# First version of a fused cross-attention plus top-1 expert FFN kernel: hand-scheduled five-engine software pipeline over the batch in raw Bass

A Trainium2 kernel in raw Bass, reviewed for correctness before it was run.

## The reference

~~~python
import numpy as np
import jax
import jax.numpy as jnp
def _softmax(x, axis=-1):
    return jax.nn.softmax(x, axis=axis)
def _gelu(x):
    return jax.nn.gelu(x, approximate=True)
def _silu(x):
    return jax.nn.silu(x)
def _sigmoid(x):
    return jax.nn.sigmoid(x)
def _layernorm(x, axis=-1, eps=1e-05):
    m = jnp.mean(x, axis=axis, keepdims=True)
    v = jnp.var(x, axis=axis, keepdims=True)
    return (x - m) / jnp.sqrt(v + eps)
def _scatter_add(tgt, idx, src, axis=0):
    return tgt.at[idx].add(src)
def _segment_sum(src, seg, n):
    return jax.ops.segment_sum(src, seg, n)
kernel_name = 'mk_xattn_ffn_d1_seqx_r8_addac0'
def setup_inputs(seed: int=0):
    np.random.seed(seed)
    _w = jnp.asarray
    def _rec_inputs():
        import jax
        import jax.numpy as jnp
        _rk = jax.random.key(seed)
        x = -0.0002928 + 1 * jax.random.normal(jax.random.fold_in(_rk, 1), (16, 256, 128), jnp.float32)
        _lenS = 256 - jax.random.randint(jax.random.fold_in(_rk, 7), (16,), 0, max(1, 256 // 4) + 1, jnp.int32)
        _lenS2 = 64 - jax.random.randint(jax.random.fold_in(_rk, 8), (16,), 0, max(1, 64 // 4) + 1, jnp.int32)
        _ctx_1024P = jax.random.normal(jax.random.fold_in(_rk, 11), (16, 16, 128), jnp.float32)
        _ctx_1024c = jax.random.dirichlet(jax.random.fold_in(_rk, 511), 0.3 * jnp.ones((16,), jnp.float32), (16, 64))
        _ctx_1024t = jnp.einsum('bsk,bkd->bsd', _ctx_1024c, _ctx_1024P)
        _ctx_1024t = _ctx_1024t * jax.lax.rsqrt(jnp.mean(jnp.square(_ctx_1024t)) + 1e-12) * 0.953939
        ctx_1024 = -1.39393e-06 + 0.999914 * (_ctx_1024t + 0.3 * jax.random.normal(jax.random.fold_in(_rk, 611), (16, 64, 128), jnp.float32))
        return (x, ctx_1024)
    x, ctx_1024 = _rec_inputs()
    def _L0_xattn_setup():
        import jax, jax.numpy as jnp
        import numpy as np
        EMBED_DIM = 128
        NUM_HEADS = 16
        HEAD_DIM = EMBED_DIM // NUM_HEADS
        B, NQ, K = (2, 256, 256)
        key = jax.random.key(seed)
        ks = jax.random.split(key, 11)
        s = 1.0 / np.sqrt(EMBED_DIM)
        return {'Q_input': jax.random.normal(ks[0], (B, NQ, EMBED_DIM), jnp.float32), 'K_input': jax.random.normal(ks[1], (B, K, EMBED_DIM), jnp.float32), 'V_input': jax.random.normal(ks[2], (B, K, EMBED_DIM), jnp.float32), 'Wq': jax.random.normal(ks[3], (EMBED_DIM, EMBED_DIM), jnp.float32) * s, 'bq': jnp.zeros((EMBED_DIM,), jnp.float32), 'Wk': jax.random.normal(ks[4], (EMBED_DIM, EMBED_DIM), jnp.float32) * s, 'bk': jnp.zeros((EMBED_DIM,), jnp.float32), 'Wv': jax.random.normal(ks[5], (EMBED_DIM, EMBED_DIM), jnp.float32) * s, 'bv': jnp.zeros((EMBED_DIM,), jnp.float32), 'Wo': jax.random.normal(ks[6], (EMBED_DIM, EMBED_DIM), jnp.float32) * s, 'bo': jnp.zeros((EMBED_DIM,), jnp.float32)}
    _L0_xattn_all = _L0_xattn_setup()
    _L0_xattn_in = {k: v for k, v in _L0_xattn_all.items() if k in ('Wq', 'bq', 'Wk', 'bk', 'Wv', 'bv', 'Wo', 'bo')}
    del _L0_xattn_all
    def _L0_ffn_setup():
        import jax, jax.numpy as jnp
        import numpy as np
        D_MODEL = 128
        D_FF = 512
        NUM_EXPERTS = 8
        B, N = (16, 128)
        key = jax.random.key(seed)
        ks = jax.random.split(key, 7)
        s_in = 1.0 / np.sqrt(D_MODEL)
        s_ff = 1.0 / np.sqrt(D_FF)
        return {'x': jax.random.normal(ks[0], (B, N, D_MODEL), dtype=jnp.float32), 'Wr': jax.random.uniform(ks[1], (D_MODEL, NUM_EXPERTS), jnp.float32, -s_in, s_in), 'br': jax.random.uniform(ks[2], (NUM_EXPERTS,), jnp.float32, -s_in, s_in), 'W1': jax.random.uniform(ks[3], (NUM_EXPERTS, D_MODEL, D_FF), jnp.float32, -s_in, s_in), 'b1': jax.random.uniform(ks[4], (NUM_EXPERTS, D_FF), jnp.float32, -s_in, s_in), 'W2': jax.random.uniform(ks[5], (NUM_EXPERTS, D_FF, D_MODEL), jnp.float32, -s_ff, s_ff), 'b2': jax.random.uniform(ks[6], (NUM_EXPERTS, D_MODEL), jnp.float32, -s_ff, s_ff)}
    _L0_ffn_all = _L0_ffn_setup()
    _L0_ffn_in = {k: v for k, v in _L0_ffn_all.items() if k in ('Wr', 'br', 'W1', 'b1', 'W2', 'b2')}
    del _L0_ffn_all
    return {'x': x, 'ctx_1024': ctx_1024, 'L0_xattn_Wq': _L0_xattn_in['Wq'], 'L0_xattn_bq': _L0_xattn_in['bq'], 'L0_xattn_Wk': _L0_xattn_in['Wk'], 'L0_xattn_bk': _L0_xattn_in['bk'], 'L0_xattn_Wv': _L0_xattn_in['Wv'], 'L0_xattn_bv': _L0_xattn_in['bv'], 'L0_xattn_Wo': _L0_xattn_in['Wo'], 'L0_xattn_bo': _L0_xattn_in['bo'], 'L0_ffn_Wr': _L0_ffn_in['Wr'], 'L0_ffn_br': _L0_ffn_in['br'], 'L0_ffn_W1': _L0_ffn_in['W1'], 'L0_ffn_b1': _L0_ffn_in['b1'], 'L0_ffn_W2': _L0_ffn_in['W2'], 'L0_ffn_b2': _L0_ffn_in['b2']}
def reference(x, ctx_1024, L0_xattn_Wq, L0_xattn_bq, L0_xattn_Wk, L0_xattn_bk, L0_xattn_Wv, L0_xattn_bv, L0_xattn_Wo, L0_xattn_bo, L0_ffn_Wr, L0_ffn_br, L0_ffn_W1, L0_ffn_b1, L0_ffn_W2, L0_ffn_b2):
    import jax
    import jax.numpy as jnp
    def _L0_xattn_ref(Q_input, K_input, V_input, Wq, bq, Wk, bk, Wv, bv, Wo, bo):
        import jax, jax.numpy as jnp
        import numpy as np
        EMBED_DIM = 128
        NUM_HEADS = 16
        HEAD_DIM = EMBED_DIM // NUM_HEADS
        B, NQ, K = (2, 256, 256)
        b, n_q, _ = Q_input.shape
        k = K_input.shape[1]
        Q = Q_input @ Wq.T + bq
        Kp = K_input @ Wk.T + bk
        V = V_input @ Wv.T + bv
        Q = Q.reshape(b, n_q, NUM_HEADS, HEAD_DIM).transpose(0, 2, 1, 3)
        Kp = Kp.reshape(b, k, NUM_HEADS, HEAD_DIM).transpose(0, 2, 1, 3)
        V = V.reshape(b, k, NUM_HEADS, HEAD_DIM).transpose(0, 2, 1, 3)
        scores = jnp.einsum('bhqd,bhkd->bhqk', Q, Kp) / jnp.sqrt(jnp.float32(HEAD_DIM))
        weights = jax.nn.softmax(scores, axis=-1)
        attn = jnp.einsum('bhqk,bhkd->bhqd', weights, V)
        attn = attn.transpose(0, 2, 1, 3).reshape(b, n_q, EMBED_DIM)
        return attn @ Wo.T + bo
    def _L0_ffn_ref(x, Wr, br, W1, b1, W2, b2):
        import jax, jax.numpy as jnp
        import numpy as np
        D_MODEL = 128
        D_FF = 512
        NUM_EXPERTS = 8
        B, N = (16, 128)
        scores = jnp.einsum('bh,he->be', x.mean(axis=1), Wr) + br
        top1 = jnp.argmax(scores, axis=-1)
        w1 = W1[top1]
        c1 = b1[top1]
        w2 = W2[top1]
        c2 = b2[top1]
        h = jax.nn.relu(jnp.einsum('bnh,bhf->bnf', x, w1) + c1[:, None, :])
        out = jnp.einsum('bnf,bfh->bnh', h, w2) + c2[:, None, :]
        return out
    x = x + _L0_xattn_ref(_layernorm(x, axis=-1), ctx_1024, ctx_1024, L0_xattn_Wq, L0_xattn_bq, L0_xattn_Wk, L0_xattn_bk, L0_xattn_Wv, L0_xattn_bv, L0_xattn_Wo, L0_xattn_bo)
    x = x + _L0_ffn_ref(_layernorm(x, axis=-1), L0_ffn_Wr, L0_ffn_br, L0_ffn_W1, L0_ffn_b1, L0_ffn_W2, L0_ffn_b2)
    return x
_drawn_inputs = setup_inputs
def setup_inputs(seed=0):
    import zlib
    import numpy as np
    out = dict(_drawn_inputs(seed))
    spreads = {'L0_xattn_bq': (0.0, 0.1),
     'L0_xattn_bk': (0.0, 0.8),
     'L0_xattn_bv': (0.0, 0.1),
     'L0_xattn_bo': (0.0, 0.1)}
    factors = {'L0_ffn_b1': 3.152}
    for name, (base, spread) in spreads.items():
        noise = np.random.default_rng([zlib.crc32(name.encode()), seed]).standard_normal(out[name].shape)
        drawn = base * np.exp(spread * noise) if base else spread * noise
        out[name] = jnp.asarray(drawn.astype(out[name].dtype))
    for name, factor in factors.items():
        out[name] = (out[name] * factor).astype(out[name].dtype)
    return out
~~~

## The kernel

A first version; none has passed the check yet.

The kernel runs layernorm, cross-attention, the second layernorm, routing and the selected expert's FFN for 16 batch items, with up to five items in flight across the engines. Scores use float32r matmuls on a three-part hi/lo split of Q and K stacked on 96 rows. Sixteen extra rows add the negated row maximum, so the exponentials come out already transposed for the PV product. Semaphores alone order the engines. Steps -1 to 4 and 15 to 18 are peeled, and a `Fori` loop covers steps 5 to 14.

~~~python
import numpy as np
import concourse.bass as bass
from concourse import mybir
from contextlib import ExitStack
F32 = mybir.dt.float32
F32R = mybir.dt.float32r
U32 = mybir.dt.uint32
ALU = mybir.AluOpType
ACT = mybir.ActivationFunctionType
AX_X = mybir.AxisListType.X
P = 128
HEADS = 16
HG = 4
GROUPS = HEADS // HG
PARTS = 3
EPS = 1e-5
_WIDTHS = [("ident", P), ("wq_t", P), ("wk_t", P), ("wv_t", P), ("wo_t", P), ("bv_row", P), ("bo_row", P),
           ("wr", 8), ("br_row", 8), ("bq_col", 1), ("bk_col", 1), ("k_mask", HG), ("v_mask", 64), ("head_sel", HEADS)]
COL = {}
_at = 0
for _name, _w in _WIDTHS:
    COL[_name] = (_at, _at + _w)
    _at += _w
CONST_W = _at
def xattn_moe_kernel(nc, x, ctx_t, consts, experts, out):
    B, TOK, D = x.shape
    KEYS = ctx_t.shape[2] // 2
    QT = TOK // P
    HD = D // HEADS
    FC = 4
    F = FC * P
    NE = experts.shape[0]
    GR = HG * HD
    SR = PARTS * GR
    MR = SR + HEADS
    GK = HG * KEYS
    PAIRS = HEADS // 2
    SCALE = 1.0 / float(np.sqrt(np.float32(HD)))
    assert D == P and QT == 2 and 2 * KEYS == P and SR == 96
    with ExitStack() as ctx:
        def sb(name, shape, dt=F32):
            return ctx.enter_context(nc.sbuf_tensor(name, shape, dt))
        def psum(name, shape):
            return ctx.enter_context(nc.psum_tensor(name, shape, F32))
        def sem(name):
            return ctx.enter_context(nc.semaphore(name))
        cst = sb("cst", [P, CONST_W])
        ctx_sb = sb("ctx_sb", [P, B, 2 * KEYS])
        x_sb = sb("x_sb", [P, B, QT, D])
        minus_half = sb("minus_half", [P, QT])
        stats1 = sb("stats1", [P, 2, QT, 6])
        mv1 = sb("mv1", [P, 2, QT, 2])
        rstd1 = sb("rstd1", [P, 2, QT, 1])
        ve1 = sb("ve1", [P, 2, QT, 1])
        stats2 = sb("stats2", [P, 2, QT, 6])
        mv2 = sb("mv2", [P, 2, QT, 2])
        rstd2 = sb("rstd2", [P, 2, QT, 1])
        ve2 = sb("ve2", [P, 2, QT, 1])
        xn1 = sb("xn1", [P, 2, QT, D])
        xn1_t = sb("xn1_t", [P, TOK])
        q_parts = sb("q_parts", [P, 2, PARTS, TOK], F32R)
        q_stack = sb("q_stack", [P, 2, GROUPS, TOK], F32R)
        k_parts = sb("k_parts", [P, PARTS, B * KEYS], F32R)
        k_stack = sb("k_stack", [SR, GROUPS, B * KEYS])
        k_diag = sb("k_diag", [P, 2, GROUPS * GK], F32R)
        v_sb = sb("v_sb", [P, B, D])
        v_diag = sb("v_diag", [P, PAIRS, 32])
        negmax = sb("negmax", [P, 2, QT, HEADS])
        negmax_t = sb("negmax_t", [HEADS, 2, TOK], F32R)
        probs_t = sb("probs_t", [P, PAIRS, TOK])
        inv_sum = sb("inv_sum", [P, TOK])
        attn_t = sb("attn_t", [P, TOK])
        x_bo = sb("x_bo", [P, 2, QT, D])
        x1 = sb("x1", [P, 2, QT, D])
        x1_b2 = sb("x1_b2", [P, 2, QT, D])
        xn2 = sb("xn2", [P, 2, QT, D])
        xn2_t = sb("xn2_t", [P, 2, TOK])
        tok_sum = sb("tok_sum", [P, 2])
        route = sb("route", [1, NE])
        route_top = sb("route_top", [1, 8])
        expert_id = sb("expert_id", [1, 2, 8], U32)
        EW = F + FC + F + D
        ew = sb("ew", [P, 2, EW])
        hid_t = sb("hid_t", [P, FC, TOK])
        y_sb = sb("y_sb", [P, 2, QT, D])
        ps_max = [psum(f"ps_max{k}", [P, 512]) for k in range(2)]
        ps_pv = psum("ps_pv", [P, 2, TOK])
        ps_q = psum("ps_q", [P, 2, TOK])
        ps_o = psum("ps_o", [P, 2, TOK])
        ps_ring = [psum(f"ps_ring{k}", [P, 2, TOK]) for k in range(3)]
        def const(name):
            a, b = COL[name]
            return cst[:, a:b]
        def w1_of(par, c):
            return ew[:, par, c * P:(c + 1) * P]
        def b1_of(par, c):
            return ew[:, par, F + c:F + c + 1]
        def w2_of(par, c):
            return ew[:, par, F + FC + c * D:F + FC + (c + 1) * D]
        def b2_of(par):
            return ew[:, par, F + FC + F:EW]
        XLOADS = [0, 1, 4, 10, B]
        x_in = [sem(f"x_in{k}") for k in range(len(XLOADS) - 1)]
        cst_in = sem("cst_in")
        ctx_in = sem("ctx_in")
        kstack_in = sem("kstack_in")
        qstack_in = [sem(f"qstack_in{k}") for k in range(2)]
        max_in = [sem(f"max_in{k}") for k in range(2)]
        expert_in = [sem(f"expert_in{k}") for k in range(2)]
        y_out = [sem(f"y_out{k}") for k in range(2)]
        sel_done = sem("sel_done")
        khi_copied = sem("khi_copied")
        v_ready = sem("v_ready")
        st1_raw = sem("st1_raw")
        st1_done = sem("st1_done")
        xn1_done = sem("xn1_done")
        max_done = sem("max_done")
        qhi_copied = sem("qhi_copied")
        q_done = sem("q_done")
        vdiag_done = sem("vdiag_done")
        inv_done = sem("inv_done")
        attn_done = sem("attn_done")
        x1_done = sem("x1_done")
        st2_raw = sem("st2_raw")
        st2_done = sem("st2_done")
        xn2_done = sem("xn2_done")
        route_done = sem("route_done")
        top_done = sem("top_done")
        id_done = sem("id_done")
        y_done = sem("y_done")
        khi_done = sem("khi_done")
        xn1t_done = sem("xn1t_done")
        qhi_done = sem("qhi_done")
        maxt_done = sem("maxt_done")
        hid_done = sem("hid_done")
        exp_done = sem("exp_done")
        xn2t_done = sem("xn2t_done")
        k_proj = sem("k_proj")
        v_proj = sem("v_proj")
        tr1_done = sem("tr1_done")
        q_proj = sem("q_proj")
        smax_done = sem("smax_done")
        tmax_done = sem("tmax_done")
        s_done = sem("s_done")
        pv_done = sem("pv_done")
        o_proj = sem("o_proj")
        tr2_done = sem("tr2_done")
        logit_done = sem("logit_done")
        up_done = sem("up_done")
        down_done = sem("down_done")
        half_set = sem("half_set")
        ve1_done = sem("ve1_done")
        rstd1_done = sem("rstd1_done")
        xbo_done = sem("xbo_done")
        kdiag_done = sem("kdiag_done")
        x1b2_done = sem("x1b2_done")
        ve2_done = sem("ve2_done")
        rstd2_done = sem("rstd2_done")
        LAST = B + 3
        def pipeline(engine, step, after_step=None):
            def peeled(t):
                step(0, t, lambda k: 0 <= t + k < B, lambda k: t + k)
                if after_step and t in after_step:
                    after_step[t]()
            for t in range(-1, 5):
                peeled(t)
            with engine.Fori(2, B // 2 - 1) as i:
                for j in (1, 2):
                    step(i, j, lambda k: True, lambda k: 4)
            for t in range(B - 1, LAST):
                peeled(t)
        block = ctx.enter_context(nc.Block())
        @block.sync
        def _(sp):
            def load_x(k):
                a, b = XLOADS[k], XLOADS[k + 1]
                sp.dma_start(x_sb[:, a:b], x[a:b].rearrange("b (p q) d -> p b q d", q=QT)).then_inc(x_in[k], 16)
            load_x(0)
            load_x(1)
            load_x(2)
            load_x(3)
            sp.wait_ge(khi_done, 2)
            sp.wait_ge(khi_copied, 4)
            for g in range(GROUPS):
                sp.dma_start(k_stack[:, g, :], k_parts[GR * g:GR * (g + 1)].bitcast(F32)).then_inc(kstack_in, 16)
            def step(i, j, has, age):
                if has(0):
                    n, u, par = 2 * i + j, i + j // 2, j % 2
                    sp.wait_ge(q_done, n + 1)
                    if age(0) >= 2:
                        sp.wait_ge(s_done, GROUPS * (n - 1))
                    for g in range(GROUPS):
                        sp.dma_start(q_stack[0:SR, par, g, :].bitcast(F32),
                                     q_parts[GR * g:GR * (g + 1), par].bitcast(F32)).then_inc(qstack_in[par], 16)
                if has(-1):
                    n, par = 2 * i + j - 1, (j - 1) % 2
                    sp.wait_ge(maxt_done, n + 1)
                    sp.dma_start(q_stack[SR:MR, par].bitcast(F32),
                                 negmax_t[:, par, :].bitcast(F32).unsqueeze(1).to_broadcast([HEADS, GROUPS, TOK])
                                 ).then_inc(max_in[par], 16)
                if has(-2):
                    n, par = 2 * i + j - 2, (j - 2) % 2
                    if age(-2) >= 2:
                        sp.wait_ge(down_done, n - 1)
                        sp.wait_ge(x1b2_done, n - 1)
                    sp.wait_ge(id_done, n + 1)
                    e = sp.value_load(expert_id[0:1, par, 0:1], min_val=0, max_val=NE - 1)
                    sp.dma_start(ew[:, par, :], experts[bass.ds(e, 1)].rearrange("o p c -> p (o c)")
                                 ).then_inc(expert_in[par], 16)
                if has(-3):
                    n, par = 2 * i + j - 3, (j - 3) % 2
                    sp.wait_ge(y_done, n + 1)
                    sp.dma_start(out[bass.ds(n, 1)].rearrange("b (p q) d -> p (b q d)", q=QT),
                                 y_sb[:, par].rearrange("p q d -> p (q d)")).then_inc(y_out[par], 16)
            pipeline(sp, step)
            for par in range(2):
                sp.wait_ge(y_out[par], 16 * (B // 2))
        @block.gpsimd
        def _(pool):
            nc.gpsimd.memset(minus_half[:], -0.5).then_inc(half_set, 1)
            def rsqrt(i, j, mv, ve, rstd, st_done, ve_done, rstd_done):
                n, par = 2 * i + j, j % 2
                pool.wait_ge(st_done, n + 1)
                nc.gpsimd.tensor_scalar(ve[:, par], mv[:, par, :, 1:2], EPS, None, ALU.add).then_inc(ve_done, 1)
                pool.wait_ge(ve_done, n + 1)
                nc.gpsimd.tensor_tensor(rstd[:, par], ve[:, par], minus_half[:].unsqueeze(2), ALU.pow
                                        ).then_inc(rstd_done, 1)
            def step(i, j, has, age):
                if has(1):
                    rsqrt(i, j + 1, mv1, ve1, rstd1, st1_done, ve1_done, rstd1_done)
                if has(-2):
                    n, par = 2 * i + j - 2, (j - 2) % 2
                    if age(-2) >= 2:
                        pool.wait_ge(x1_done, n - 1)
                    nc.gpsimd.tensor_tensor(x_bo[:, par], x_sb[:, bass.ds(n, 1)].rearrange("p o q d -> p (o q) d"),
                                            const("bo_row").unsqueeze(1).to_broadcast([P, QT, D]), ALU.add
                                            ).then_inc(xbo_done, 1)
                if has(0):
                    n, par = 2 * i + j, j % 2
                    if age(0) >= 2:
                        pool.wait_ge(s_done, GROUPS * (n - 1))
                    for g in range(GROUPS):
                        nc.gpsimd.tensor_tensor(
                            k_diag[0:SR, par, g * GK:(g + 1) * GK].rearrange("r (h k) -> r h k", h=HG),
                            k_stack[:, g, bass.ds(n * KEYS, KEYS)].unsqueeze(1).to_broadcast([SR, HG, KEYS]),
                            const("k_mask")[0:SR].unsqueeze(2).to_broadcast([SR, HG, KEYS]), ALU.mult
                        ).then_inc(kdiag_done, 1)
                if has(-3):
                    n, u, par = 2 * i + j - 3, i + (j - 3) // 2, (j - 3) % 2
                    pool.wait_ge(expert_in[par], 16 * (u + 1))
                    if age(-3) >= 2:
                        pool.wait_ge(y_done, n - 1)
                    nc.gpsimd.tensor_tensor(x1_b2[:, par], x1[:, par],
                                            b2_of(par).unsqueeze(1).to_broadcast([P, QT, D]), ALU.add
                                            ).then_inc(x1b2_done, 1)
                if has(-2):
                    rsqrt(i, j - 2, mv2, ve2, rstd2, st2_done, ve2_done, rstd2_done)
            pool.wait_ge(half_set, 1)
            pool.wait_ge(x_in[0], 16)
            def rest_loaded():
                pool.wait_ge(cst_in, 16)
                pool.wait_ge(kstack_in, 16 * GROUPS)
                for k in range(1, len(x_in)):
                    pool.wait_ge(x_in[k], 16)
            pipeline(pool, step, {-1: rest_loaded})
        @block.scalar
        def _(act):
            act.dma_start(cst[:], consts).then_inc(cst_in, 16)
            act.dma_start(ctx_sb[:], ctx_t.rearrange("b p k -> p b k")).then_inc(ctx_in, 16)
            act.wait_ge(cst_in, 16)
            for c in range(2):
                act.wait_ge(k_proj, c + 1)
                nc.scalar.activation(k_parts[:, 0, c * 512:(c + 1) * 512], ps_max[c][:], ACT.Identity,
                                     bias=const("bk_col")).then_inc(khi_done, 1)
            def exp_group(i, j, g):
                n = 2 * i + j
                act.wait_ge(s_done, GROUPS * n + g + 1)
                nc.scalar.activation(probs_t[:, 2 * g:2 * g + 2, :], ps_ring[(2 + g) % 3][:], ACT.Exp,
                                     scale=SCALE).then_inc(exp_done, 1)
            def step(i, j, has, age):
                if has(0):
                    n, u, par = 2 * i + j, i + j // 2, j % 2
                    act.wait_ge(q_proj, n + 1)
                    if age(0) >= 2:
                        act.wait_ge(qstack_in[par], 16 * GROUPS * u)
                    nc.scalar.activation(q_parts[:, par, 0, :], ps_q[:, 1, :], ACT.Identity,
                                         bias=const("bq_col")).then_inc(qhi_done, 1)
                if has(-1):
                    n, u, par = 2 * i + j - 1, i + (j - 1) // 2, (j - 1) % 2
                    act.wait_ge(tmax_done, n + 1)
                    if age(-1) >= 2:
                        act.wait_ge(max_in[par], 16 * u)
                    nc.scalar.copy(negmax_t[:, par, :], ps_q[0:HEADS, 1, :]).then_inc(maxt_done, 1)
                if has(-3):
                    n, u, par = 2 * i + j - 3, i + (j - 3) // 2, (j - 3) % 2
                    act.wait_ge(expert_in[par], 16 * (u + 1))
                    if age(-3) >= 1:
                        act.wait_ge(down_done, n)
                    for c in range(FC):
                        act.wait_ge(up_done, 2 * n + c // 2 + 1)
                        nc.scalar.activation(hid_t[:, c, :], ps_ring[c // 2][:, c % 2, :], ACT.Relu,
                                             bias=b1_of(par, c)).then_inc(hid_done, 1)
                if has(1):
                    n = 2 * i + j + 1
                    act.wait_ge(tr1_done, n + 1)
                    if age(1) >= 1:
                        act.wait_ge(q_proj, n)
                    nc.scalar.copy(xn1_t[:], ps_q[:, 0, :]).then_inc(xn1t_done, 1)
                if has(-1):
                    if age(-1) >= 1:
                        act.wait_ge(pv_done, 2 * i + j - 1)
                    exp_group(i, j - 1, 0)
                    exp_group(i, j - 1, 1)
                if has(-2):
                    n, par = 2 * i + j - 2, (j - 2) % 2
                    act.wait_ge(tr2_done, n + 1)
                    if age(-2) >= 2:
                        act.wait_ge(up_done, 2 * (n - 1))
                        act.wait_ge(logit_done, n - 1)
                    nc.scalar.activation(xn2_t[:, par, :], ps_o[:, 1, :], ACT.Identity,
                                         accum_out=tok_sum[:, par:par + 1]).then_inc(xn2t_done, 1)
                if has(-1):
                    exp_group(i, j - 1, 2)
                    exp_group(i, j - 1, 3)
            pipeline(act, step)
        @block.tensor
        def _(pe):
            ident = const("ident")
            pe.wait_ge(cst_in, 16)
            pe.wait_ge(ctx_in, 16)
            for c in range(2):
                nc.tensor.matmul(ps_max[c][:], const("wk_t"), ctx_sb[:, c * (B // 2):(c + 1) * (B // 2), 0:KEYS],
                                 start=True, stop=True).then_inc(k_proj, 1)
            def project_v():
                for n in range(B):
                    bank = ([ps_o] + ps_ring)[n // 4].rearrange("p a t -> p (a t)")
                    mm = nc.tensor.matmul(bank[:, (n % 4) * D:(n % 4 + 1) * D],
                                          ctx_sb[:, n, :], const("wv_t"), start=True, stop=True)
                    if n % 4 == 3:
                        mm.then_inc(v_proj, 1)
                pe.wait_ge(v_ready, 4)
            def scores_for_max(i, j, q, age):
                n, par = 2 * i + j, j % 2
                for half in range(2):
                    use = 2 * q + half
                    if age >= 1 or use >= 2:
                        pe.wait_ge(max_done, 4 * n + use - 1)
                    for g in (2 * half, 2 * half + 1):
                        mm = nc.tensor.matmul(ps_max[half][:, (g % 2) * GK:(g % 2 + 1) * GK],
                                              q_stack[0:SR, par, g, q * P:(q + 1) * P],
                                              k_diag[0:SR, par, g * GK:(g + 1) * GK], start=True, stop=True)
                    mm.then_inc(smax_done, 1)
            def scores_t(i, j, g, age, ffn_before):
                n, par = 2 * i + j, j % 2
                if g == 0 and age >= 1:
                    pe.wait_ge(exp_done, 4 * n)
                if g in (1, 2):
                    if age >= 1:
                        pe.wait_ge(exp_done, 4 * (n - 1) + g + 1)
                    if ffn_before:
                        pe.wait_ge(hid_done, 4 * (n - 2) + 2 * g)
                if g == 3:
                    pe.wait_ge(exp_done, 4 * n + 1)
                for c in range(2):
                    mm = nc.tensor.matmul(ps_ring[(2 + g) % 3][:, c, :],
                                          k_diag[0:MR, par, (2 * g + c) * P:(2 * g + c + 1) * P],
                                          q_stack[0:MR, par, g, :], start=True, stop=True)
                mm.then_inc(s_done, 1)
            def up(i, j, half, ring_used):
                n, par = 2 * i + j, j % 2
                if ring_used:
                    pe.wait_ge(exp_done, 4 * (n + 1) + half + 2)
                for c in (2 * half, 2 * half + 1):
                    mm = nc.tensor.matmul(ps_ring[half][:, c % 2, :], w1_of(par, c), xn2_t[:, par, :],
                                          start=True, stop=True)
                mm.then_inc(up_done, 1)
            def down(i, j, half):
                n, par = 2 * i + j, j % 2
                for c in (2 * half, 2 * half + 1):
                    pe.wait_ge(hid_done, 4 * n + c + 1)
                    for q in range(QT):
                        mm = nc.tensor.matmul(ps_pv[:, 0, q * P:(q + 1) * P], hid_t[:, c, q * P:(q + 1) * P],
                                              w2_of(par, c), start=(c == 0 and q == 0), stop=(c == FC - 1),
                                              skip_group_check=True)
                if half == 1:
                    mm.then_inc(down_done, 1)
            def step(i, j, has, age):
                if has(-1):
                    n, u, par = 2 * i + j - 1, i + (j - 1) // 2, (j - 1) % 2
                    pe.wait_ge(qstack_in[par], 16 * GROUPS * (u + 1))
                    pe.wait_ge(kdiag_done, GROUPS * (n + 1))
                    scores_for_max(i, j - 1, 0, age(-1))
                if has(0):
                    n = 2 * i + j
                    pe.wait_ge(xn1t_done, n + 1)
                    nc.tensor.matmul(ps_q[:, 1, :], const("wq_t"), xn1_t[:], start=True, stop=True
                                     ).then_inc(q_proj, 1)
                if has(-1):
                    scores_for_max(i, j - 1, 1, age(-1))
                if has(-2):
                    n = 2 * i + j - 2
                    if has(-3):
                        pe.wait_ge(attn_done, n)
                    if has(-4):
                        pe.wait_ge(y_done, n - 1)
                    pe.wait_ge(vdiag_done, n + 1)
                    for a in range(2):
                        pe.wait_ge(exp_done, GROUPS * n + 2 * a + 2)
                        for part in range(2):
                            for tile in range(4):
                                c = 4 * a + tile
                                m0, m1 = COL["v_mask"][0] + 32 * a, COL["v_mask"][0] + 32 * (a + 1)
                                weights = v_diag[:, c, :] if part == 0 else cst[:, m0:m1]
                                mm = nc.tensor.matmul(ps_pv[32 * tile:32 * (tile + 1), part, :], weights,
                                                      probs_t[:, c, :], start=(a == 0 and part == 0),
                                                      stop=(a == 1), tile_position=(0, 32 * tile),
                                                      skip_group_check=True)
                    mm.then_inc(pv_done, 1)
                if has(-1):
                    n, par = 2 * i + j - 1, (j - 1) % 2
                    pe.wait_ge(max_done, 4 * (n + 1))
                    if has(0):
                        pe.wait_ge(q_done, n + 2)
                    elif age(-1) >= 1:
                        pe.wait_ge(maxt_done, n)
                    for q in range(QT):
                        mm = nc.tensor.transpose(ps_q[0:HEADS, 1, q * P:(q + 1) * P], negmax[:, par, q, :], ident)
                    mm.then_inc(tmax_done, 1)
                if has(-3):
                    n, u, par = 2 * i + j - 3, i + (j - 3) // 2, (j - 3) % 2
                    pe.wait_ge(expert_in[par], 16 * (u + 1))
                    pe.wait_ge(xn2t_done, n + 1)
                    up(i, j - 3, 0, has(-2))
                if has(-2):
                    n = 2 * i + j - 2
                    pe.wait_ge(attn_done, n + 1)
                    if age(-2) >= 1:
                        pe.wait_ge(route_done, n)
                    for q in range(QT):
                        mm = nc.tensor.matmul(ps_o[:, 0, q * P:(q + 1) * P], attn_t[:, q * P:(q + 1) * P],
                                              const("wo_t"), start=True, stop=True)
                    mm.then_inc(o_proj, 1)
                if has(-3):
                    up(i, j - 3, 1, has(-2))
                if has(1):
                    n, par = 2 * i + j + 1, (j + 1) % 2
                    pe.wait_ge(xn1_done, QT * (n + 1))
                    if has(-1):
                        pe.wait_ge(maxt_done, n - 1)
                    elif has(0):
                        pe.wait_ge(q_done, n)
                    for q in range(QT):
                        mm = nc.tensor.transpose(ps_q[:, 0, q * P:(q + 1) * P], xn1[:, par, q, :], ident)
                    mm.then_inc(tr1_done, 1)
                if has(-3):
                    n = 2 * i + j - 3
                    if has(-2):
                        pe.wait_ge(attn_done, n + 2)
                    elif age(-3) >= 1:
                        pe.wait_ge(y_done, n)
                    down(i, j - 3, 0)
                if has(-1):
                    n, u, par = 2 * i + j - 1, i + (j - 1) // 2, (j - 1) % 2
                    pe.wait_ge(max_in[par], 16 * (u + 1))
                    scores_t(i, j - 1, 0, age(-1), has(-3))
                    scores_t(i, j - 1, 1, age(-1), has(-3))
                if has(-2):
                    n, par = 2 * i + j - 2, (j - 2) % 2
                    pe.wait_ge(xn2_done, QT * (n + 1))
                    for q in range(QT):
                        mm = nc.tensor.transpose(ps_o[:, 1, q * P:(q + 1) * P], xn2[:, par, q, :], ident)
                    mm.then_inc(tr2_done, 1)
                if has(-1):
                    scores_t(i, j - 1, 2, age(-1), has(-3))
                    scores_t(i, j - 1, 3, age(-1), has(-3))
                if has(-2):
                    n, par = 2 * i + j - 2, (j - 2) % 2
                    pe.wait_ge(xn2t_done, n + 1)
                    nc.tensor.matmul(ps_o[0:1, 0, 0:NE], tok_sum[:, par:par + 1], const("wr"),
                                     start=True, stop=True).then_inc(logit_done, 1)
                if has(-3):
                    down(i, j - 3, 1)
            pipeline(pe, step, {0: project_v})
        @block.vector
        def _(dve):
            dve.wait_ge(x_in[0], 16)
            dve.wait_ge(cst_in, 16)
            def prepare_k():
                a, b = COL["head_sel"]
                for par in range(2):
                    nc.vector.tensor_copy(
                        k_diag[SR:MR, par, :].rearrange("r (h k) -> r h k", h=HEADS),
                        cst[SR:MR, a:b].unsqueeze(2).to_broadcast([HEADS, HEADS, KEYS])).then_inc(sel_done, 1)
                for c in range(2):
                    cols = slice(c * 512, (c + 1) * 512)
                    dve.wait_ge(khi_done, c + 1)
                    nc.vector.scalar_tensor_tensor(
                        out=k_parts[:, 2, cols], in0=ps_max[c][:], scalar=const("bk_col"),
                        in1=k_parts[:, 0, cols].bitcast(F32), op0=ALU.add, op1=ALU.subtract).then_inc(khi_copied, 1)
                    nc.vector.tensor_copy(k_parts[:, 1, cols], k_parts[:, 0, cols].bitcast(F32)
                                          ).then_inc(khi_copied, 1)
                for k in range(1, len(x_in)):
                    dve.wait_ge(x_in[k], 16)
            def prepare_v():
                for c in range(4):
                    dve.wait_ge(v_proj, c + 1)
                    bank = ([ps_o] + ps_ring)[c]
                    nc.vector.tensor_tensor(v_sb[:, 4 * c:4 * (c + 1), :],
                                            bank.rearrange("p a (b d) -> p (a b) d", d=D),
                                            const("bv_row").unsqueeze(1).to_broadcast([P, 4, D]), ALU.add
                                            ).then_inc(v_ready, 1)
                dve.wait_ge(v_ready, 4)
            def reduce_max(i, j, q, half):
                n, par = 2 * i + j, j % 2
                dve.wait_ge(smax_done, 4 * n + 2 * q + half + 1)
                nc.vector.tensor_reduce(negmax[:, par, q, half * 8:(half + 1) * 8],
                                        ps_max[half][:].rearrange("p (h k) -> p h k", k=KEYS),
                                        AX_X, ALU.max, negate=True).then_inc(max_done, 1)
            def step(i, j, has, age):
                if has(1):
                    n, par = 2 * i + j + 1, (j + 1) % 2
                    for q in range(QT):
                        st = nc.vector.bn_stats(stats1[:, par, q, :],
                                                x_sb[:, bass.ds(n, 1), q, :].rearrange("p o d -> p (o d)"))
                    st.then_inc(st1_raw, 1)
                if has(-1):
                    if age(-1) >= 2:
                        dve.wait_ge(tmax_done, 2 * i + j - 2)
                    reduce_max(i, j - 1, 0, 0)
                if has(1):
                    dve.wait_ge(st1_raw, n + 1)
                    if age(1) >= 2:
                        dve.wait_ge(xn1_done, QT * (n - 1))
                    for q in range(QT):
                        st = nc.vector.bn_aggr(mv1[:, par, q, :], stats1[:, par, q, :])
                    st.then_inc(st1_done, 1)
                if has(-1):
                    reduce_max(i, j - 1, 0, 1)
                if has(0):
                    n0, par0 = 2 * i + j, j % 2
                    dve.wait_ge(qhi_done, n0 + 1)
                    nc.vector.scalar_tensor_tensor(
                        out=q_parts[:, par0, 1, :], in0=ps_q[:, 1, :], scalar=const("bq_col"),
                        in1=q_parts[:, par0, 0, :].bitcast(F32), op0=ALU.add, op1=ALU.subtract
                    ).then_inc(qhi_copied, 1)
                    nc.vector.tensor_copy(q_parts[:, par0, 2, :], q_parts[:, par0, 0, :].bitcast(F32)
                                          ).then_inc(q_done, 1)
                if has(-1):
                    reduce_max(i, j - 1, 1, 0)
                    reduce_max(i, j - 1, 1, 1)
                if has(1):
                    dve.wait_ge(rstd1_done, n + 1)
                    if age(1) >= 2:
                        dve.wait_ge(tr1_done, n - 1)
                    for q in range(QT):
                        nc.vector.tensor_scalar(xn1[:, par, q, :],
                                                x_sb[:, bass.ds(n, 1), q, :].rearrange("p o d -> p (o d)"),
                                                mv1[:, par, q, 0:1], rstd1[:, par, q, :],
                                                ALU.subtract, ALU.mult).then_inc(xn1_done, 1)
                if has(-2):
                    n, par = 2 * i + j - 2, (j - 2) % 2
                    dve.wait_ge(pv_done, n + 1)
                    if age(-2) >= 1:
                        dve.wait_ge(attn_done, n)
                        dve.wait_ge(o_proj, n)
                    nc.vector.reciprocal(inv_sum[:], ps_pv[:, 1, :]).then_inc(inv_done, 1)
                    dve.wait_ge(inv_done, n + 1)
                    nc.vector.tensor_tensor(attn_t[:], ps_pv[:, 0, :], inv_sum[:], ALU.mult).then_inc(attn_done, 1)
                if has(-1):
                    n = 2 * i + j - 1
                    if age(-1) >= 1:
                        dve.wait_ge(pv_done, n)
                    nc.vector.tensor_tensor(
                        v_diag[:].rearrange("p (a t) c -> p a t c", a=2),
                        v_sb[:, bass.ds(n, 1), :].rearrange("p o (t c) -> p o t c", c=32).to_broadcast([P, 2, 4, 32]),
                        const("v_mask").rearrange("p (a c) -> p a c", a=2).unsqueeze(2).to_broadcast([P, 2, 4, 32]),
                        ALU.mult).then_inc(vdiag_done, 1)
                if has(-2):
                    n, par = 2 * i + j - 2, (j - 2) % 2
                    dve.wait_ge(o_proj, n + 1)
                    dve.wait_ge(xbo_done, n + 1)
                    if age(-2) >= 2:
                        dve.wait_ge(x1b2_done, n - 1)
                        dve.wait_ge(xn2_done, QT * (n - 1))
                    nc.vector.tensor_tensor(x1[:, par], ps_o[:, 0, :].rearrange("p (q d) -> p q d", q=QT),
                                            x_bo[:, par], ALU.add).then_inc(x1_done, 1)
                    dve.wait_ge(x1_done, n + 1)
                    for q in range(QT):
                        st = nc.vector.bn_stats(stats2[:, par, q, :], x1[:, par, q, :])
                    st.then_inc(st2_raw, 1)
                    dve.wait_ge(st2_raw, n + 1)
                    for q in range(QT):
                        st = nc.vector.bn_aggr(mv2[:, par, q, :], stats2[:, par, q, :])
                    st.then_inc(st2_done, 1)
                    dve.wait_ge(rstd2_done, n + 1)
                    if age(-2) >= 2:
                        dve.wait_ge(tr2_done, n - 1)
                    for q in range(QT):
                        nc.vector.tensor_scalar(xn2[:, par, q, :], x1[:, par, q, :], mv2[:, par, q, 0:1],
                                                rstd2[:, par, q, :], ALU.subtract, ALU.mult).then_inc(xn2_done, 1)
                if has(-2):
                    n, u, par = 2 * i + j - 2, i + (j - 2) // 2, (j - 2) % 2
                    dve.wait_ge(logit_done, n + 1)
                    if age(-2) >= 1:
                        dve.wait_ge(id_done, n)
                    if age(-2) >= 2:
                        dve.wait_ge(expert_in[par], 16 * u)
                    nc.vector.scalar_tensor_tensor(out=route[:], in0=ps_o[0:1, 0, 0:NE], scalar=1.0 / TOK,
                                                   in1=const("br_row")[0:1], op0=ALU.mult, op1=ALU.add
                                                   ).then_inc(route_done, 1)
                    dve.wait_ge(route_done, n + 1)
                    nc.vector.max(route_top[:], route[:]).then_inc(top_done, 1)
                    dve.wait_ge(top_done, n + 1)
                    nc.vector.max_index(expert_id[:, par, :], route_top[:], route[:]).then_inc(id_done, 1)
                if has(-3):
                    n, u, par = 2 * i + j - 3, i + (j - 3) // 2, (j - 3) % 2
                    dve.wait_ge(down_done, n + 1)
                    dve.wait_ge(x1b2_done, n + 1)
                    if age(-3) >= 2:
                        dve.wait_ge(y_out[par], 16 * u)
                    nc.vector.tensor_tensor(y_sb[:, par], ps_pv[:, 0, :].rearrange("p (q d) -> p q d", q=QT),
                                            x1_b2[:, par], ALU.add).then_inc(y_done, 1)
            pipeline(dve, step, {-1: prepare_k, 0: prepare_v})
_ARGS = ["x", "ctx_t", "consts", "experts"]
def kernel(**inputs):
    import concourse.bacc as _bacc
    from concourse.bass_utils import run_bass_kernel_spmd as _run
    a = {k: np.asarray(v) for k, v in inputs.items()}
    x, ctx = a["x"], a["ctx_1024"]
    B, TOK, D = x.shape
    KEYS = ctx.shape[1]
    W1, W2 = a["L0_ffn_W1"], a["L0_ffn_W2"]
    NE, _, F = W1.shape
    HD = D // HEADS
    f32 = np.float32
    order = np.arange(D).reshape(2, 4, 2, HD).transpose(1, 0, 2, 3).reshape(D)
    parts = {name: np.zeros((P, b - a_), f32) for name, (a_, b) in COL.items()}
    parts["ident"][:] = np.eye(P, dtype=f32)
    parts["wq_t"][:] = a["L0_xattn_Wq"].T
    parts["wk_t"][:] = a["L0_xattn_Wk"].T
    parts["wv_t"][:] = a["L0_xattn_Wv"].T[:, order]
    parts["wo_t"][:] = a["L0_xattn_Wo"].T[order]
    parts["bv_row"][:] = a["L0_xattn_bv"][order][None]
    parts["bo_row"][:] = a["L0_xattn_bo"][None]
    parts["wr"][:] = a["L0_ffn_Wr"]
    parts["br_row"][:] = a["L0_ffn_br"][None]
    parts["bq_col"][:, 0] = a["L0_xattn_bq"]
    parts["bk_col"][:, 0] = a["L0_xattn_bk"]
    rows = np.arange(PARTS * HG * HD)
    parts["k_mask"][rows, rows // (PARTS * HD)] = 1.0
    col = np.arange(64)
    parts["v_mask"][:] = ((col % 32) // 8)[None] == (2 * (col // 32))[None] + (np.arange(P) // KEYS)[:, None]
    parts["head_sel"][rows.size:rows.size + HEADS] = np.eye(HEADS, dtype=f32)
    consts = np.concatenate([parts[name] for name in COL], axis=1)
    experts = np.concatenate([
        W1,
        a["L0_ffn_b1"].reshape(NE, F // P, P).transpose(0, 2, 1),
        W2.reshape(NE, F // P, P, D).transpose(0, 2, 1, 3).reshape(NE, P, F // P * D),
        np.broadcast_to(a["L0_ffn_b2"][:, None, :], (NE, P, D)),
    ], axis=2)
    arrays = {"x": x, "ctx_t": np.concatenate([ctx, ctx], axis=1).transpose(0, 2, 1), "consts": consts, "experts": experts}
    nc = _bacc.Bacc("TRN2", target_bir_lowering=False, num_devices=1)
    in_map, args = {}, []
    for name in _ARGS:
        v = np.ascontiguousarray(arrays[name])
        in_map[f"in_{name}"] = v
        args.append(nc.dram_tensor(f"in_{name}", v.shape, mybir.dt.from_np(v.dtype), kind="ExternalInput").ap())
    args.append(nc.dram_tensor("out_y", x.shape, F32, kind="ExternalOutput").ap())
    xattn_moe_kernel(nc, *args)
    r = _run(nc, [in_map], core_ids=[0])
    return r.results[0]["out_y"]
~~~

## The check

The check is the build for the chip, then a run in the instruction-level simulator with its race detector on. The run must end, and the outputs must be finite and agree with the reference within bounds. The ways it can end:

A. it passes
B. a data race: two accesses to the same memory (SBUF, PSUM or DRAM) that nothing orders, a PSUM bank conflict among them
C. a semaphore race: a wait that different increments can meet, or an increment or clear that is not ordered with a wait and can change what the wait sees
D. deadlock or hang: instructions wait on each other for ever, whether the build finds the cycle, the simulator stops, or the run times out
E. NaN or inf turns up in an output or on the way
F. wrong values: finite, but they differ from the reference by more than the check allows
G. a read of memory that was never written or still holds another tile's data, or an access out of bounds
H. the build refuses the kernel: no space, an operand or instruction that the hardware rules do not allow, or a check of the builder such as low-precision accumulation
I. the chip stops the program with an error

## The review, before the run

**Trip coverage.** `range(-1, 5)`, then `Fori(2, 7)` with j in (1, 2) giving t = 5..14, then `range(15, 19)`. In the loop t+1 ≤ 15 and t-4 ≥ 1, so `has` = True and `age` = 4 are valid. With j-3 negative, `(j - 3) // 2` and `% 2` still give n//2 and n%2.

**PSUM banks.** Eight banks are allocated, exactly full.
- `ps_q`: q_proj(t) waits `xn1t_done`, and ACT's hi read precedes DVE's lo read through `qhi_done`. The negmax transpose waits `q_done, n + 2`. The xn1 transpose waits `maxt_done`, or `q_done` at t=0. No two engines meet here.
- `ps_o`: o_proj waits `route_done, n`. tr2 waits `xn2_done`, which follows DVE's x1 read. The logits wait `xn2t_done`, and route waits `logit_done`. Fully serial.
- `ps_pv`: PV waits `y_done, n - 1` and `attn_done, n`. `down` waits `attn_done, n + 2`, or `y_done, n` at t=18.
- `ps_ring`: g uses banks 2,0,1,2. `up` waits `exp_done` 4(n+1)+2 and +3; scores wait `hid_done` 4(n-2)+2 and +4. At t=18 `ring_used` is false, but `down(14)` already waited for all four relus.
- `ps_max`: the wait `4 * n + use - 1` names the previous use of the same bank. Its K-projection use is closed through khi_copied, kstack_in and kdiag_done.

**Accumulation bits.** In PV each quadrant starts once, at a=0, part=0. By the Trainium skill's PSUM page, that clears the bank within that quadrant, so part 1 overwrites first and a=1 adds. `down` starts only at c=0, q=0 over all quadrants, which is sound.

**Reused buffers.**
- `q_stack` waits `s_done, GROUPS * (n - 1)`; `k_diag` waits the same count.
- `ew` waits `down_done` and `x1b2_done` at n-1; ACT's b1 read is covered because `down` waited `hid_done`.
- `probs_t` waits `pv_done`, `hid_t` waits `down_done`, and `v_diag` waits `pv_done`.
- `negmax` waits `tmax_done`, `y_sb` waits `y_out`, and `expert_id` waits `expert_in`.
- `stats1`, `ve1` and `rstd1` close through the rstd1/st1 chain.

**Unwaited semaphores.** Nothing waits on `sel_done`. PE reads rows 96..111 only after `max_done, 4 * (n + 1)`, which later DVE instructions raise. `qhi_copied` is likewise covered by the later `q_done`.

**Same-engine reads.** `inv_done`, `x1_done`, `st1_raw`, `st2_raw`, `route_done`, `top_done`, `ve_done`, `v_ready` and `half_set` are all waited. mv1 and mv2 are covered through the Pool round trip.

**DMA semaphores.** `qstack_in[par]` is always awaited at a full multiple of 64: 64(u+1) on PE, 64u on ACT. The next DMAs of that parity start only after PE has consumed the previous ones. x loads have one semaphore each.

**Deadlock.** At step t, PV needs exp(t-2), finished in ACT step t-1. up1 needs o_proj, which needs attn; attn needs PV, which comes earlier in PE order. Scores g2 and g3 need only exp g0 and the relus. The logits need xn2t, which ACT issues before exp g2. Pool's first `kstack_in` wait is fed by `prepare_k`, which needs from Pool only rstd1 of batch 0. No cycle found.

**Layout.** Stack row = 3r+part, so `rows // 24` gives the head. Parts pair as khi·qhi, khi·qlo and klo·qhi. `order` puts (a, tile, h2, hd) at tile·32+16a+8·h2+hd, matching `v_mask` and `Wo.T[order]`. Tokens are p·2+q in both load and store.

**Numerics.** The rounded negmax is common to a row and cancels in the normalisation. Other matmuls are fp32, so the argmax should hold.

**Least trust.** Builder acceptance. `q_stack[0:SR, par, g, :]` is [96,256] while its DMA source is [32,3,256]. The K matmul writes [128,512] from a [128,8,64] operand. float32r tiles are filled by DMA through `bitcast(F32)`. Element counts agree, and neither DMA side steps partitions in a later dimension, which is the form the skill's DMA page warns against. Pow on Pool and register pressure in the loop are smaller doubts.

Chances: A 0.64, B 0.08, C 0.02, D 0.04, E 0.02, F 0.04, G 0.02, H 0.13, I 0.01.

Forecast: A.

## The result

The version passed the check.

## Why

The check shows that the whole kernel builds, ends, raises no race and agrees with the reference. No run with a part left out is shown, so the reasons below come from the code. Every slip named here is not run.

**`ps_pv`.** PV and the expert's down projection share this bank. `pe.wait_ge(y_done, n - 1)` guards PV. In steady state it is doubled: in the same step, `scores_for_max` for q=1 has already waited for `max_done` at 4n+1, where n is its own item, t-1. DVE raises that only after the previous step's `y_sb` addition. At t=17 `has(-1)` is false, so PV of item 15 has no such cover. It needs `y_done` at 14, which covers item 13. One less there would let PV write the bank while DVE may still be reading it.

**Accumulation bits.** PV uses `start=(a == 0 and part == 0)`. If part 1 also started at a=0, it would clear the bits under part 0. The a=1 product would then overwrite part 0, and its masked columns would put zeros in the rows of heads 0 to 7. `start=(c == 0 and q == 0)` protects `down` in the same way. With `c == 0` alone, the q=1 start would make the q=0 half lose its first chunk.

**`ps_ring`.** The waits in `up` repeat what PV of item n+1 already required, namely `exp_done` at 4(n+1)+4. At t=18, where `ring_used` is false, the same fact covers the exponentials: PV of item 15 at t=17 waited for `exp_done` at 64. The last readers of banks 0 and 1 by then are the relus of item 14, and `down` of item 14 waited for those at t=17. Of the `hid_done` waits in `scores_t`, the one that carries weight is `pe.wait_ge(hid_done, 4 * (n - 2) + 2 * g)` at g=2. `down(i, j - 3, 1)` comes later in PE order, so nothing earlier makes PE wait for the relus of chunks 2 and 3 in bank 1. With one relu fewer in the count, PE could overwrite that bank under ACT.

**Start-up.** Pool reaches `rest_loaded` only after step -1. DVE's `prepare_k` also follows its step -1, which waits for `rstd1_done`. Had Pool waited for `kstack_in` first, Pool would wait for the stack DMAs. Those wait for `khi_copied`, and DVE would still be waiting for Pool's `rstd1_done`.

**Selector rows.** Nothing waits for `sel_done`. PE reads rows 96 to 111 first in `scores_t`, after `pe.wait_ge(max_done, 4 * (n + 1))`. DVE raises `max_done` in instructions behind the two selector copies.

**Layout.** The source `q_parts[GR * g:GR * (g + 1), par]` is walked as (row, part, token), so the stack row is 3r+part. `rows // (PARTS * HD)` therefore gives the head. A mask built for a part-major stack would mix heads.

**Space and operands.** The SBUF tensors come to about 128 KiB per partition, the PSUM tensors fill eight banks, and there are 63 semaphores. The build accepted the unequal DMA shapes, the `bitcast(F32)` fills and `ALU.pow` on Pool.

The evidence does not settle how near the outputs came to the bounds. It also does not settle whether both lo parts were needed, or which of the doubled waits the detector relied on.

## On a chip

A simulator pass does not show the chip's own rounding. The Trainium skill's page "ScalarE: Activation LUTs" reports exp off by up to 165 ULP on trn2, and no chip run of this kernel is shown, so agreement, float32r rounding and speed there stay open.

## The review in hindsight

The forecast was right. The deciding step was to count waits bank by bank and to follow the peeled steps as well as the loop, including the start-up chain through `prepare_k`. Least trust went to builder acceptance, and the build accepted each form named there.

For t=18 the review wrote that "`down(14)` already waited for all four relus". That closure holds: those relus are the last readers of banks 0 and 1, and ACT issues them after the exponentials of item 15, which PV of item 15 had also waited for. One closure was thinner than it read. For `ps_pv` the review listed the waits without asking which were doubled, so it did not say that t=17 depends on `y_done` alone.

It also gave H 0.13 without counting SBUF. The declarations add up to about 128 KiB against roughly 208 KiB usable, which would have settled the space part of that outcome.

## What to carry to other kernels

In a hand-synchronised pipeline, trace the drain steps separately: a wait that is doubled in steady state may be the only one left when an earlier stage has run out of items. For each shared PSUM bank, find the wait that nothing earlier in the engine's own order already implies, and check that count first. Where two regions of one bank accumulate at the same time in the same quadrant, check that they use disjoint columns and that, in each round, only the first matmul in that quadrant carries the start flag, because it clears the bits of the whole bank there.
